# Moving the value projections to another PSUM bank and computing the softmax reciprocals one slot earlier in the hand-synchronised two-layer attention pipeline

A Trainium2 kernel in raw Bass, reviewed for correctness before it was run.

## The reference

~~~python
import numpy as np
import jax
import jax.numpy as jnp
def _softmax(x, axis=-1):
    return jax.nn.softmax(x, axis=axis)
def _gelu(x):
    return jax.nn.gelu(x, approximate=True)
def _silu(x):
    return jax.nn.silu(x)
def _sigmoid(x):
    return jax.nn.sigmoid(x)
def _layernorm(x, axis=-1, eps=1e-05):
    m = jnp.mean(x, axis=axis, keepdims=True)
    v = jnp.var(x, axis=axis, keepdims=True)
    return (x - m) / jnp.sqrt(v + eps)
def _scatter_add(tgt, idx, src, axis=0):
    return tgt.at[idx].add(src)
def _segment_sum(src, seg, n):
    return jax.ops.segment_sum(src, seg, n)
kernel_name = 'mk_adj_preln_d2_adj_r2_e9e8a5'
def setup_inputs(seed: int=0):
    np.random.seed(seed)
    _w = jnp.asarray
    def _rec_inputs():
        import jax
        import jax.numpy as jnp
        _gk = jax.random.key(seed)
        x = 7.34e-05 + 1 * jax.random.normal(jax.random.fold_in(_gk, 1), (64, 128, 256), jnp.float32)
        _a = jax.random.bernoulli(jax.random.fold_in(_gk, 2), 0.0625, (128, 128))
        _a = jnp.logical_or(_a, jnp.swapaxes(_a, -1, -2))
        _a = jnp.logical_or(_a, jnp.eye(128, dtype=bool))
        _af = _a.astype(jnp.float32)
        adj = _af
        return (x, adj)
    x, adj = _rec_inputs()
    def _L0_gnn_setup():
        import jax, jax.numpy as jnp
        import numpy as np
        B, N, D, H = (16, 1025, 256, 8)
        LN_EPS = 1e-05
        def _make_mask(key, n):
            n_proto = n - 1
            adj = jax.random.bernoulli(key, 0.03, (n_proto, n_proto)).astype(jnp.float32)
            adj = jnp.clip(adj + adj.T + jnp.eye(n_proto, dtype=jnp.float32), 0.0, 1.0)
            mask = jnp.zeros((n, n), dtype=jnp.float32)
            mask = mask.at[0, :].set(1.0).at[:, 0].set(1.0)
            mask = mask.at[1:, 1:].set(adj)
            return mask
        key = jax.random.key(seed)
        ks = jax.random.split(key, 7)
        s = 1.0 / np.sqrt(D)
        return {'x': jax.random.normal(ks[0], (B, N, D), dtype=jnp.float32), 'w_qkv': jax.random.uniform(ks[1], (D, 3 * D), dtype=jnp.float32, minval=-s, maxval=s), 'w_proj': jax.random.uniform(ks[2], (D, D), dtype=jnp.float32, minval=-s, maxval=s), 'b_proj': jnp.zeros((D,), dtype=jnp.float32), 'ln_gamma': jnp.ones((D,), dtype=jnp.float32), 'ln_beta': jnp.zeros((D,), dtype=jnp.float32), 'attn_mask': _make_mask(ks[3], N)}
    _L0_gnn_all = _L0_gnn_setup()
    _L0_gnn_in = {k: v for k, v in _L0_gnn_all.items() if k in ('w_qkv', 'w_proj', 'b_proj', 'ln_gamma', 'ln_beta')}
    del _L0_gnn_all
    def _L1_gnn_setup():
        import jax, jax.numpy as jnp
        import numpy as np
        B, N, D, H = (4, 1024, 256, 8)
        HD = D // H
        key = jax.random.key(seed)
        ks = jax.random.split(key, 10)
        x = jax.random.normal(ks[0], (B, N, D), dtype=jnp.float32)
        adj = (jax.random.uniform(ks[1], (N, N)) < 0.1).astype(jnp.float32)
        s = 1.0 / np.sqrt(D)
        Wq = jax.random.normal(ks[2], (D, D), dtype=jnp.float32) * s
        Wk = jax.random.normal(ks[3], (D, D), dtype=jnp.float32) * s
        Wv = jax.random.normal(ks[4], (D, D), dtype=jnp.float32) * s
        Wo = jax.random.normal(ks[5], (D, D), dtype=jnp.float32) * s
        bq = jnp.zeros((D,), jnp.float32)
        bk = jnp.zeros((D,), jnp.float32)
        bv = jnp.zeros((D,), jnp.float32)
        bo = jnp.zeros((D,), jnp.float32)
        return {'x': x, 'adj': adj, 'Wq': Wq, 'bq': bq, 'Wk': Wk, 'bk': bk, 'Wv': Wv, 'bv': bv, 'Wo': Wo, 'bo': bo}
    _L1_gnn_all = _L1_gnn_setup()
    _L1_gnn_in = {k: v for k, v in _L1_gnn_all.items() if k in ('Wq', 'bq', 'Wk', 'bk', 'Wv', 'bv', 'Wo', 'bo')}
    del _L1_gnn_all
    return {'x': x, 'adj': adj, 'L0_gnn_w_qkv': _L0_gnn_in['w_qkv'], 'L0_gnn_w_proj': _L0_gnn_in['w_proj'], 'L0_gnn_b_proj': _L0_gnn_in['b_proj'], 'L0_gnn_ln_gamma': _L0_gnn_in['ln_gamma'], 'L0_gnn_ln_beta': _L0_gnn_in['ln_beta'], 'L1_gnn_Wq': _L1_gnn_in['Wq'], 'L1_gnn_bq': _L1_gnn_in['bq'], 'L1_gnn_Wk': _L1_gnn_in['Wk'], 'L1_gnn_bk': _L1_gnn_in['bk'], 'L1_gnn_Wv': _L1_gnn_in['Wv'], 'L1_gnn_bv': _L1_gnn_in['bv'], 'L1_gnn_Wo': _L1_gnn_in['Wo'], 'L1_gnn_bo': _L1_gnn_in['bo']}
def reference(x, adj, L0_gnn_w_qkv, L0_gnn_w_proj, L0_gnn_b_proj, L0_gnn_ln_gamma, L0_gnn_ln_beta, L1_gnn_Wq, L1_gnn_bq, L1_gnn_Wk, L1_gnn_bk, L1_gnn_Wv, L1_gnn_bv, L1_gnn_Wo, L1_gnn_bo):
    import jax
    import jax.numpy as jnp
    def _L0_gnn_ref(x, w_qkv, w_proj, b_proj, ln_gamma, ln_beta, attn_mask):
        import jax, jax.numpy as jnp
        import numpy as np
        B, N, D, H = (16, 1025, 256, 8)
        LN_EPS = 1e-05
        def _make_mask(key, n):
            n_proto = n - 1
            adj = jax.random.bernoulli(key, 0.03, (n_proto, n_proto)).astype(jnp.float32)
            adj = jnp.clip(adj + adj.T + jnp.eye(n_proto, dtype=jnp.float32), 0.0, 1.0)
            mask = jnp.zeros((n, n), dtype=jnp.float32)
            mask = mask.at[0, :].set(1.0).at[:, 0].set(1.0)
            mask = mask.at[1:, 1:].set(adj)
            return mask
        b, n, d = x.shape
        hd = d // H
        scale = hd ** (-0.5)
        qkv = (x @ w_qkv).reshape(b, n, 3, H, hd).transpose(2, 0, 3, 1, 4)
        q, k, v = (qkv[0], qkv[1], qkv[2])
        attn = jnp.einsum('bhnd,bhmd->bhnm', q, k) * scale
        attn = jnp.where(attn_mask[None, None] == 0, -jnp.inf, attn)
        attn = jax.nn.softmax(attn, axis=-1)
        o = jnp.einsum('bhnm,bhmd->bhnd', attn, v).transpose(0, 2, 1, 3).reshape(b, n, d)
        o = o @ w_proj + b_proj
        mu = jnp.mean(o, axis=-1, keepdims=True)
        var = jnp.mean(jnp.square(o - mu), axis=-1, keepdims=True)
        ln = (o - mu) * jax.lax.rsqrt(var + LN_EPS) * ln_gamma + ln_beta
        return o + ln
    def _L1_gnn_ref(x, adj, Wq, bq, Wk, bk, Wv, bv, Wo, bo):
        import jax, jax.numpy as jnp
        import numpy as np
        B, N, D, H = (4, 1024, 256, 8)
        HD = D // H
        b, n, d = x.shape
        q = (x @ Wq + bq).reshape(b, n, H, HD)
        k = (x @ Wk + bk).reshape(b, n, H, HD)
        v = (x @ Wv + bv).reshape(b, n, H, HD)
        scores = jnp.einsum('bqhd,bkhd->bhqk', q, k) / jnp.sqrt(jnp.float32(HD))
        scores = scores + (1.0 - adj)[None, None, :, :] * -1000000000.0
        attn = jax.nn.softmax(scores, axis=-1)
        out = jnp.einsum('bhqk,bkhd->bqhd', attn, v).reshape(b, n, d)
        return out @ Wo + bo
    h = jnp.maximum(_layernorm(x, axis=-1), 0.0)
    x = x + _L0_gnn_ref(h, L0_gnn_w_qkv, L0_gnn_w_proj, L0_gnn_b_proj, L0_gnn_ln_gamma, L0_gnn_ln_beta, adj)
    h = jnp.maximum(_layernorm(x, axis=-1), 0.0)
    x = x + _L1_gnn_ref(h, adj, L1_gnn_Wq, L1_gnn_bq, L1_gnn_Wk, L1_gnn_bk, L1_gnn_Wv, L1_gnn_bv, L1_gnn_Wo, L1_gnn_bo)
    return x
_drawn_inputs = setup_inputs
def setup_inputs(seed=0):
    import zlib
    import numpy as np
    out = dict(_drawn_inputs(seed))
    spreads = {'L0_gnn_b_proj': (0.0, 0.1),
     'L0_gnn_ln_gamma': (1.0, 0.2),
     'L0_gnn_ln_beta': (0.0, 0.1),
     'L1_gnn_bq': (0.0, 0.8),
     'L1_gnn_bk': (0.0, 0.8),
     'L1_gnn_bv': (0.0, 0.1),
     'L1_gnn_bo': (0.0, 0.1)}
    factors = {'L1_gnn_Wq': 3.035, 'L1_gnn_Wk': 2.884}
    for name, (base, spread) in spreads.items():
        noise = np.random.default_rng([zlib.crc32(name.encode()), seed]).standard_normal(out[name].shape)
        drawn = base * np.exp(spread * noise) if base else spread * noise
        out[name] = jnp.asarray(drawn.astype(out[name].dtype))
    for name, factor in factors.items():
        out[name] = (out[name] * factor).astype(out[name].dtype)
    return out
~~~

## The kernel before

This version passed the check below.

~~~python
import concourse.bass as bass
from concourse import mybir
from contextlib import ExitStack
fp32 = mybir.dt.float32
fp32r = mybir.dt.float32r
ALU = mybir.AluOpType
ACT = mybir.ActivationFunctionType
BATCHES, TOK, D, HEADS = 64, 128, 256, 8
HD = D // HEADS
KC = D // 128
QUADS = 128 // HD
G = 4
GROUPS = BATCHES // G
UNITS = 2 * BATCHES
SLOTS = 8
LN_EPS = 1e-5
SCALE = float(HD) ** -0.5
MASKED_FIRST = 1e30
MASKED_SECOND = 1e9
UNIT_OF_SLOT = [("A", 0), ("A", 1), ("A", 2), ("B", 0), ("A", 3), ("B", 1), ("B", 2), ("B", 3)]
PIECES = [
    ([("QK", "B", 0)], [("V", "B", 0)]),
    ([("QK", "B", 1)], [("V", "B", 1)]),
    ([("QK", "B", 2), ("T", "A", 0), ("T", "A", 1)], [("QK", "B", 3)]),
    ([("V", "B", 2), ("T", "A", 2), ("T", "A", 3)], [("V", "B", 3)]),
    ([("QK", "A", 0)], [("V", "A", 0)]),
    ([("QK", "A", 1)], [("V", "A", 1), ("T", "B", 0), ("T", "B", 1)]),
    ([("QK", "A", 2)], [("V", "A", 2), ("T", "B", 2)]),
    ([("QK", "A", 3)], [("V", "A", 3), ("T", "B", 3)]),
]
NORM_ATTN_SLOTS = (2, 3, 4, 6)
X_BETA_SLOTS = (3, 4, 5, 7)
FIRST_PIECES = [("T", "A", b) for b in range(G)] + [(k, "A", i) for i in range(G) for k in ("QK", "V")]
def wait_apart(engine, semaphore, value, passed):
    engine.wait_ge(semaphore, value)
    engine.sem_inc(passed, 1)
class Pass:
    def __init__(self, g, a=True, b=True, ahead=True):
        self.g, self.a, self.b, self.ahead = g, a, b, ahead
        self.first, self.last = not b, not a
    def active(self, slot):
        return self.a if UNIT_OF_SLOT[slot][0] == "A" else self.b
    def unit(self, slot):
        before = sum(self.active(s) for s in range(slot))
        if self.first:
            return before
        if self.last:
            return UNITS - G + before
        return self.g * SLOTS - G + before
    def pieces(self, slot, half):
        out = []
        for kind, stream, i in PIECES[slot][half]:
            if stream == "A" and self.ahead:
                out.append((kind, stream, i, self.g + 1))
            if stream == "B" and kind == "T" and self.a:
                out.append((kind, stream, i, self.g))
            if stream == "B" and kind != "T" and self.b:
                out.append((kind, stream, i, self.g - 1))
        return out
    def finished(self, slot):
        if slot > 0:
            if not self.active(slot - 1):
                return None
            stream, b = UNIT_OF_SLOT[slot - 1]
            return stream, b, (self.g if stream == "A" else self.g - 1), self.unit(slot - 1)
        if isinstance(self.g, int) and self.g < 2:
            return None
        return "B", G - 1, self.g - 2, self.unit(0) - 1
HEAD_ORDER = [q + QUADS * c for q in range(QUADS) for c in range(KC)]
END = ("B", G - 1, GROUPS - 1, UNITS - 1)
def each_slot(engine, slot_of):
    for slot in range(SLOTS):
        slot_of(Pass(0, b=False), slot)
    slot_of(Pass(1), 0)
    with engine.Fori(1, GROUPS - 1) as g:
        for slot in range(1, SLOTS):
            slot_of(Pass(g), slot)
        slot_of(Pass(g + 1), 0)
    for slot in range(1, SLOTS):
        slot_of(Pass(GROUPS - 1, ahead=False), slot)
    for slot in range(SLOTS):
        slot_of(Pass(GROUPS, a=False, ahead=False), slot)
def unit_of_b(b, group):
    return (group + 1) * SLOTS - G + UNIT_OF_SLOT.index(("B", b))
def gnn_stack_kernel(nc, x, adj, w_qkv, w_proj, b_proj, ln_gamma, ln_beta,
                     Wq, bq, Wk, bk, Wv, bv, Wo, bo, out):
    ctx = ExitStack()
    with ctx:
        def sb(name, shape, dt=fp32):
            return ctx.enter_context(nc.sbuf_tensor(name, shape, dt))
        def bank(name):
            return ctx.enter_context(nc.psum_tensor(name, [128, 512], fp32))
        def sem(name):
            return ctx.enter_context(nc.semaphore(name))
        def per_stream(name):
            return {"A": sem(name + "_a"), "B": sem(name + "_b")}
        w_in = {s: sb(f"w_in_{s}", [128, KC, 3 * D]) for s in "AB"}
        w_hi = {s: sb(f"w_hi_{s}", [128, KC, 3 * D], fp32r) for s in "AB"}
        w_lo = {s: sb(f"w_lo_{s}", [128, KC, 3 * D], fp32r) for s in "AB"}
        w_out = {s: sb(f"w_out_{s}", [128, KC, D]) for s in "AB"}
        adjacency = sb("adjacency", [TOK, TOK])
        penalty = {s: sb(f"penalty_{s}", [TOK, TOK]) for s in "AB"}
        ident = sb("ident", [128, 128])
        gamma_row = sb("gamma_row", [128, D])
        beta_row = sb("beta_row", [128, D])
        bproj_row = sb("bproj_row", [128, D])
        bo_row = sb("bo_row", [128, D])
        bqk_col = sb("bqk_col", [128, 2 * KC])
        bv_col = sb("bv_col", [128, KC])
        bv_wide = sb("bv_wide", [128, KC, 128])
        eps_col = sb("eps_col", [128, G])
        power_col = sb("power_col", [128, G])
        x_in = sb("x_in", [TOK, G, D])
        x_beta = sb("x_beta", [TOK, G, D])
        normed = {s: sb(f"normed_{s}", [TOK, G, D]) for s in "AB"}
        hT_hi = {s: sb(f"hT_hi_{s}", [128, KC, G * TOK], fp32r) for s in "AB"}
        hT_lo = {s: sb(f"hT_lo_{s}", [128, KC, G * TOK], fp32r) for s in "AB"}
        qkT = {s: sb(f"qkT_{s}", [128, 2 * KC, G * TOK]) for s in "AB"}
        v = {s: sb(f"v_{s}", [TOK, G, D]) for s in "AB"}
        attn_out = sb("attn_out", [TOK, G, D])
        attn_ln = sb("attn_ln", [TOK, G, D])
        x_mid = sb("x_mid", [TOK, G, D])
        x_mid_bias = sb("x_mid_bias", [TOK, G, D])
        y = sb("y", [TOK, G, D])
        moments = {s: sb(f"moments_{s}", [TOK, G, 6]) for s in "ABO"}
        mean_var = {s: sb(f"mean_var_{s}", [TOK, G, 2]) for s in "ABO"}
        var_eps = {s: sb(f"var_eps_{s}", [TOK, G]) for s in "ABO"}
        rstd = {s: sb(f"rstd_{s}", [TOK, G]) for s in "ABO"}
        neg_scores = sb("neg_scores", [TOK, HEADS, TOK])
        neg_max = sb("neg_max", [TOK, HEADS])
        probs = sb("probs", [TOK, HEADS, TOK])
        row_sum = sb("row_sum", [TOK, HEADS])
        recip = sb("recip", [TOK, HEADS])
        recip_wide = sb("recip_wide", [TOK, HEADS, HD])
        probsT = sb("probsT", [TOK, HEADS, TOK])
        recipT = sb("recipT", [128, KC, TOK])
        oT = sb("oT", [128, KC, TOK])
        head_bank = [bank(f"head_bank{j}") for j in range(QUADS)]
        half_bank = [bank(f"half_bank{j}") for j in range(2)]
        recip_out_bank = bank("recip_out_bank")
        oT_bank = bank("oT_bank")
        scores_ps = [head_bank[h % QUADS][:, (h // QUADS) * TOK:(h // QUADS + 1) * TOK] for h in range(HEADS)]
        rT_ps, out_ps, oT_ps = recip_out_bank[:, 0:256], recip_out_bank[:, 256:512], oT_bank[:, 0:256]
        s_weights, s_rows, s_adj = sem("weights_loaded"), sem("rows_loaded"), sem("adj_loaded")
        s_load = [sem(f"x_loaded{b}") for b in range(G)]
        s_store = [sem(f"y_stored{b}") for b in range(G)]
        s_pool_const, s_dve_const, s_bias_mm = sem("pool_consts"), sem("dve_consts"), sem("bias_product")
        s_scores, s_pT, s_rT = sem("scores_done"), sem("probsT_halves_done"), sem("recipT_done")
        s_pv, s_out = sem("pv_done"), sem("out_done")
        s_T, s_V, s_QK = per_stream("hT_done"), per_stream("v_done"), per_stream("qk_done")
        s_T_hi, s_T_sb = per_stream("hT_hi_copied"), per_stream("hT_lo_copied")
        s_V_sb, s_QK_sb = per_stream("v_copied"), per_stream("qk_copied")
        s_pT_sb = [sem("probsT_low_copied"), sem("probsT_high_copied")]
        s_rT_sb, s_oT_sb, s_out_read = sem("recipT_copied"), sem("oT_scaled"), sem("out_read")
        s_passed_dve, s_passed_sp = sem("dve_waits_passed"), sem("sp_waits_passed")
        s_negmax, s_exp, s_recip = sem("masked_with_max"), sem("exp_done"), sem("recip_done")
        s_recip_wide = sem("recip_widened")
        s_moments = {s: sem(f"moments_done_{s}") for s in "ABO"}
        s_stats = {s: sem(f"stats_done_{s}") for s in "ABO"}
        s_vareps = {s: sem(f"vareps_done_{s}") for s in "ABO"}
        s_rstd = {s: sem(f"rstd_done_{s}") for s in "ABO"}
        s_norm = {s: sem(f"normed_{s}") for s in "ABO"}
        s_mid_part = sem("x_mid_parts")
        s_mid, s_mid_bias = sem("x_mid_done"), sem("x_mid_bias_done")
        s_xbeta = sem("x_beta_done")
        block = ctx.enter_context(nc.Block())
        DVE_CONSTS = 14
        @block.sync
        def _(sp):
            def load_x(b, group):
                sp.dma_start(x_in[:, b, :], x[group * G + b, :, :]).then_inc(s_load[b], 16)
            for b in range(G):
                load_x(b, 0)
            for b in range(G):
                sp.sem_inc(s_store[b], 16)
            sp.dma_start(w_in["A"][:], w_qkv.rearrange("(c p) n -> p c n", p=128)).then_inc(s_weights, 16)
            sp.dma_start(w_out["A"][:], w_proj.rearrange("(c p) n -> p c n", p=128)).then_inc(s_weights, 16)
            sp.dma_start(adjacency[:], adj).then_inc(s_adj, 16)
            for i, w in enumerate((Wq, Wk, Wv)):
                sp.dma_start(w_in["B"][:, :, i * D:(i + 1) * D],
                             w.rearrange("(c p) n -> p c n", p=128)).then_inc(s_weights, 16)
            sp.dma_start(w_out["B"][:], Wo.rearrange("(c p) n -> p c n", p=128)).then_inc(s_weights, 16)
            for t, row in ((gamma_row, ln_gamma), (beta_row, ln_beta), (bproj_row, b_proj), (bo_row, bo)):
                sp.dma_start(t[:], row.rearrange("(a n) -> a n", a=1).broadcast_to([128, D])).then_inc(s_rows, 16)
            with nc.allow_non_contiguous_dma(reason="bias columns, 256 floats each"):
                for t, col in ((bqk_col[:, 0:KC], bq), (bqk_col[:, KC:2 * KC], bk), (bv_col[:], bv)):
                    sp.dma_start(t, col.rearrange("(c p) -> p c", p=128)).then_inc(s_rows, 16)
            def store(unit):
                if unit is not None and unit[0] == "B":
                    _, b, group, n = unit
                    wait_apart(sp, s_out_read, n + 1, s_passed_sp)
                    sp.dma_start(out[group * G + b, :, :], y[:, b, :]).then_inc(s_store[b], 16)
            def slot_of(p, slot):
                if p.ahead and slot == 1:
                    for b in range(G):
                        wait_apart(sp, s_norm["A"], (p.g + 1) * G, s_passed_sp)
                        wait_apart(sp, s_xbeta, p.g * G + b + 1, s_passed_sp)
                        load_x(b, p.g + 1)
                store(p.finished(slot))
            each_slot(sp, slot_of)
            store(END)
            for b in range(G):
                sp.wait_ge(s_store[b], 16 * (GROUPS + 1))
        @block.gpsimd
        def _(pool):
            nc.gpsimd.memset(ident[:], 0.0).then_inc(s_pool_const, 1)
            nc.gpsimd.memset(eps_col[:], LN_EPS).then_inc(s_pool_const, 1)
            nc.gpsimd.memset(power_col[:], -0.5).then_inc(s_pool_const, 1)
            pool.wait_ge(s_pool_const, 3)
            nc.gpsimd.affine_select(out=ident[:], in_=ident[:], compare_op=ALU.not_equal, fill=1.0, base=0,
                                    pattern=[[-1, 128]], channel_multiplier=1).then_inc(s_pool_const, 1)
            def rstd_of(kind, b0, n, group):
                count = group * (G // n) + b0 // n + 1
                pool.wait_ge(s_stats[kind], group * G + b0 + n)
                nc.gpsimd.tensor_tensor(var_eps[kind][:, b0:b0 + n], mean_var[kind][:, b0:b0 + n, 1],
                                        eps_col[:, 0:n], ALU.add).then_inc(s_vareps[kind], 1)
                pool.wait_ge(s_vareps[kind], count)
                nc.gpsimd.tensor_tensor(rstd[kind][:, b0:b0 + n], var_eps[kind][:, b0:b0 + n],
                                        power_col[:, 0:n], ALU.pow).then_inc(s_rstd[kind], 1)
            def x_beta_of(b, group):
                pool.wait_ge(s_load[b], (group + 1) * 16)
                if not (isinstance(group, int) and group == 0):
                    pool.wait_ge(s_mid, (group - 1) * G + b + 1)
                nc.gpsimd.tensor_tensor(x_beta[:, b, :], x_in[:, b, :], beta_row[:], ALU.add).then_inc(s_xbeta, 1)
            def x_mid_of(b, group):
                done = (group * G + b) * 2
                pool.wait_ge(s_norm["O"], group * G + b + 1)
                nc.gpsimd.tensor_tensor(attn_ln[:, b, :], attn_ln[:, b, :], gamma_row[:],
                                        ALU.mult).then_inc(s_mid_part, 1)
                pool.wait_ge(s_mid_part, done + 1)
                nc.gpsimd.tensor_tensor(attn_out[:, b, :], attn_out[:, b, :], attn_ln[:, b, :],
                                        ALU.add).then_inc(s_mid_part, 1)
                pool.wait_ge(s_mid_part, done + 2)
                pool.wait_ge(s_xbeta, group * G + b + 1)
                nc.gpsimd.tensor_tensor(x_mid[:, b, :], attn_out[:, b, :], x_beta[:, b, :],
                                        ALU.add).then_inc(s_mid, 1)
            def x_mid_bias_of(b, group):
                pool.wait_ge(s_mid, group * G + b + 1)
                if not (isinstance(group, int) and group == 0):
                    pool.wait_ge(s_out_read, unit_of_b(b, group - 1) + 1)
                nc.gpsimd.tensor_tensor(x_mid_bias[:, b, :], x_mid[:, b, :], bo_row[:],
                                        ALU.add).then_inc(s_mid_bias, 1)
            pool.wait_ge(s_rows, 16 * 7)
            for b in range(0, G, 2):
                rstd_of("A", b, 2, 0)
            for b in range(G):
                x_beta_of(b, 0)
            pool.wait_ge(s_dve_const, DVE_CONSTS)
            def slot_of(p, slot):
                if p.a and 4 <= slot:
                    rstd_of("B", slot - 4, 1, p.g)
                if p.ahead and slot in (2, 3):
                    rstd_of("A", 2 * (slot - 2), 2, p.g + 1)
                if p.a and slot in NORM_ATTN_SLOTS:
                    b = NORM_ATTN_SLOTS.index(slot)
                    rstd_of("O", b, 1, p.g)
                    x_mid_of(b, p.g)
                if p.ahead and slot in X_BETA_SLOTS:
                    x_beta_of(X_BETA_SLOTS.index(slot), p.g + 1)
                if slot == 0 and p.b:
                    x_mid_bias_of(2, p.g - 1)
                if slot == 1 and p.b:
                    x_mid_bias_of(3, p.g - 1)
                if slot == 5 and p.a:
                    x_mid_bias_of(0, p.g)
                if slot == 7 and p.a:
                    x_mid_bias_of(1, p.g)
            each_slot(pool, slot_of)
        @block.tensor
        def _(pe):
            copied = {"T": s_T_sb, "V": s_V_sb, "QK": s_QK_sb}
            def transposed_h(stream, b, group, units):
                pe.wait_ge(s_norm[stream], group * G + b + 1)
                if units is not None:
                    pe.wait_ge(s_negmax, units * HEADS)
                for c in range(KC):
                    mm = nc.tensor.transpose(head_bank[b][:, c * 128:(c + 1) * 128],
                                             normed[stream][:, b, c * 128:(c + 1) * 128], ident[:])
                mm.then_inc(s_T[stream], 1)
            def parts(a_hi, a_lo, b_hi, b_lo):
                return (a_hi, b_hi), (a_hi, b_lo), (a_lo, b_hi)
            def values(stream, b, group, bank):
                pe.wait_ge(s_T_sb[stream], group * G + b + 1)
                for t, (h, w) in enumerate(parts(hT_hi[stream], hT_lo[stream], w_hi[stream], w_lo[stream])):
                    for c in range(KC):
                        mm = nc.tensor.matmul(bank[:, 0:D], h[:, c, b * TOK:(b + 1) * TOK], w[:, c, 2 * D:3 * D],
                                              start=(t == 0 and c == 0), stop=(t == 2 and c == KC - 1))
                mm.then_inc(s_V[stream], 1)
            def queries_keys(stream, m, group, bank):
                pe.wait_ge(s_T_sb[stream], (group + 1) * G)
                for t, (h, w) in enumerate(parts(hT_hi[stream], hT_lo[stream], w_hi[stream], w_lo[stream])):
                    for c in range(KC):
                        mm = nc.tensor.matmul(bank[:], w[:, c, m * 128:(m + 1) * 128], h[:, c, :],
                                              start=(t == 0 and c == 0), stop=(t == 2 and c == KC - 1))
                mm.then_inc(s_QK[stream], 1)
            def piece_copied(p, slot, half):
                for kind, stream, i, group in p.pieces(slot, half):
                    if kind != "T":
                        pe.wait_ge(copied[kind][stream], group * G + i + 1)
            def piece_before_copied(p, slot, half):
                if slot > 0:
                    piece_copied(p, slot - 1, half)
                elif p.first or p.last:
                    piece_copied_at_ends(p, half)
                else:
                    pe.wait_ge((s_QK_sb, s_V_sb)[half]["A"], (p.g + 1) * G)
            def piece_copied_at_ends(p, half):
                if p.first:
                    pe.wait_ge((s_QK_sb, s_V_sb)[half]["A"], G)
            def pieces(p, slot, half, done):
                for kind, stream, i, group in p.pieces(slot, half):
                    if kind == "T":
                        transposed_h(stream, i, group, p.unit(slot) + p.active(slot))
                        continue
                    if done is not None:
                        pe.wait_ge(s_pT_sb[half], done[3] + 1)
                    piece_before_copied(p, slot, half)
                    (values if kind == "V" else queries_keys)(stream, i, group, half_bank[half])
            def scores(stream, b, group, n, p, slot):
                if b == 0:
                    pe.wait_ge(s_QK_sb[stream], (group + 1) * G)
                if not (p.first and slot == 0):
                    pe.wait_ge(s_negmax, n * HEADS)
                if slot > 0:
                    transposes = [q for half in range(2) for q in p.pieces(slot - 1, half) if q[0] == "T"]
                    for _, last_stream, last, its_group in transposes[-1:]:
                        pe.wait_ge(s_T_sb[last_stream], its_group * G + last + 1)
                elif not p.first:
                    pe.wait_ge(s_T_sb["B"], p.g * G)
                tokens = slice(b * TOK, (b + 1) * TOK)
                for h in range(HEADS):
                    c, lanes = h // QUADS, slice(HD * (h % QUADS), HD * (h % QUADS + 1))
                    nc.tensor.matmul(scores_ps[h], qkT[stream][lanes, c, tokens],
                                     qkT[stream][lanes, KC + c, tokens],
                                     start=True, stop=True).then_inc(s_scores, 1)
            def transposed_probs(n, p, slot):
                first = p is not None and p.first and slot == 1
                for half in range(2):
                    pe.wait_ge(s_exp, n * HEADS + 4 * (half + 1))
                    if not first:
                        pe.wait_ge(s_pT_sb[half], n)
                    if p is not None:
                        piece_before_copied(p, slot, half)
                    for i in range(4):
                        mm = nc.tensor.transpose(half_bank[half][:, i * TOK:(i + 1) * TOK],
                                                 probs[:, 4 * half + i, :], ident[:])
                    mm.then_inc(s_pT, 1)
                pe.wait_ge(s_recip_wide, n + 1)
                if not first:
                    pe.wait_ge(s_out_read, n)
                for c in range(KC):
                    mm = nc.tensor.transpose(rT_ps[:, c * TOK:(c + 1) * TOK],
                                             recip_wide[:, c * QUADS:(c + 1) * QUADS, :].rearrange("p h d -> p (h d)"),
                                             ident[:])
                mm.then_inc(s_rT, 1)
            def probs_values(stream, b, group, n):
                pe.wait_ge(s_V_sb[stream], group * G + b + 1)
                for half in range(2):
                    pe.wait_ge(s_pT_sb[half], n + 1)
                    if half == 0 and not (isinstance(n, int) and n == 0):
                        pe.wait_ge(s_oT_sb, n)
                    for i in range(4 * half, 4 * half + 4):
                        h = HEAD_ORDER[i]
                        c, lanes = h // QUADS, slice(HD * (h % QUADS), HD * (h % QUADS + 1))
                        mm = nc.tensor.matmul(oT_ps[lanes, c * TOK:(c + 1) * TOK],
                                              v[stream][:, b, h * HD:(h + 1) * HD],
                                              probsT[:, i, :], start=True, stop=True, skip_group_check=True)
                mm.then_inc(s_pv, 1)
            def output(stream, n):
                pe.wait_ge(s_oT_sb, n + 1)
                pe.wait_ge(s_rT_sb, n + 1)
                for c in range(KC):
                    mm = nc.tensor.matmul(out_ps, oT[:, c, :], w_out[stream][:, c, :],
                                          start=(c == 0), stop=(c == KC - 1))
                mm.then_inc(s_out, 1)
            def slot_of(p, slot):
                done = p.finished(slot)
                if done is not None:
                    transposed_probs(done[3], p, slot)
                if p.active(slot):
                    stream, b = UNIT_OF_SLOT[slot]
                    scores(stream, b, p.g if stream == "A" else p.g - 1, p.unit(slot), p, slot)
                if done is not None:
                    probs_values(*done)
                pieces(p, slot, 0, done)
                if done is not None:
                    output(done[0], done[3])
                pieces(p, slot, 1, done)
            pe.wait_ge(s_pool_const, 4)
            pe.wait_ge(s_dve_const, DVE_CONSTS - 1)
            for c in range(KC):
                mm = nc.tensor.matmul(out_ps, bv_wide[:, c, :], w_out["B"][:, c, :], start=(c == 0), stop=(c == KC - 1))
            mm.then_inc(s_bias_mm, 1)
            pe.wait_ge(s_dve_const, DVE_CONSTS)
            for kind, stream, i in FIRST_PIECES:
                if kind == "T":
                    transposed_h(stream, i, 0, None)
                    continue
                if i > 0:
                    pe.wait_ge(copied[kind][stream], i)
                if kind == "QK":
                    queries_keys(stream, i, 0, half_bank[0])
                else:
                    values(stream, i, 0, half_bank[1])
            each_slot(pe, slot_of)
            transposed_probs(END[3], None, None)
            probs_values(*END)
            output(END[0], END[3])
        @block.scalar
        def _(act):
            def copy_piece(kind, stream, i, group, half):
                if kind == "T":
                    act.wait_ge(s_T[stream], group * G + i + 1)
                    nc.scalar.activation(hT_hi[stream][:, :, i * TOK:(i + 1) * TOK],
                                         head_bank[i][:, 0:256].rearrange("p (c t) -> p c t", c=KC),
                                         ACT.Relu).then_inc(s_T_hi[stream], 1)
                if kind == "V":
                    act.wait_ge(s_V[stream], group * G + i + 1)
                    nc.scalar.copy(v[stream][:, i, :], half_bank[half][:, 0:D]).then_inc(s_V_sb[stream], 1)
            def tail(done):
                n = done[3]
                act.wait_ge(s_pT, 2 * n + 1)
                nc.scalar.copy(probsT[:, 0:4, :].rearrange("p h t -> p (h t)"), half_bank[0][:]).then_inc(s_pT_sb[0], 1)
                act.wait_ge(s_rT, n + 1)
                nc.scalar.copy(recipT[:].rearrange("p c t -> p (c t)"), rT_ps).then_inc(s_rT_sb, 1)
            def exps(n):
                for i, h in enumerate(HEAD_ORDER):
                    act.wait_ge(s_negmax, n * HEADS + i + 1)
                    nc.scalar.activation(probs[:, i, :], neg_scores[:, i, :], ACT.Exp, scale=-1.0,
                                         bias=neg_max[:, h:h + 1], accum_out=row_sum[:, h:h + 1]).then_inc(s_exp, 1)
            def slot_of(p, slot):
                done = p.finished(slot)
                if done is not None:
                    tail(done)
                if p.active(slot):
                    exps(p.unit(slot))
                for half in range(2):
                    for q in p.pieces(slot, half):
                        copy_piece(*q, half)
            for q in FIRST_PIECES:
                copy_piece(*q, 0, 1)
            each_slot(act, slot_of)
            tail(END)
        @block.vector
        def _(dve):
            count = [0]
            def const(ins):
                count[0] += 1
                ins.then_inc(s_dve_const, 1)
                dve.wait_ge(s_dve_const, count[0])
            def stats(kind, source, b, group):
                nc.vector.bn_stats(moments[kind][:, b, :], source).then_inc(s_moments[kind], 1)
                wait_apart(dve, s_moments[kind], group * G + b + 1, s_passed_dve)
                nc.vector.bn_aggr(mean_var[kind][:, b, :], moments[kind][:, b, :]).then_inc(s_stats[kind], 1)
            def stats_in(b, group):
                dve.wait_ge(s_load[b], (group + 1) * 16)
                stats("A", x_in[:, b, :], b, group)
            def stats_mid(b, group):
                dve.wait_ge(s_mid, group * G + b + 1)
                stats("B", x_mid[:, b, :], b, group)
            def norm(kind, target, source, b, group):
                nc.vector.tensor_scalar(target[:, b, :], source[:, b, :], mean_var[kind][:, b, 0:1],
                                        rstd[kind][:, b:b + 1], ALU.subtract, ALU.mult).then_inc(s_norm[kind], 1)
            def norm_in(pair, group):
                dve.wait_ge(s_rstd["A"], group * 2 + pair + 1)
                for b in (2 * pair, 2 * pair + 1):
                    norm("A", normed["A"], x_in, b, group)
            def norm_mid(b, group):
                dve.wait_ge(s_rstd["B"], group * G + b + 1)
                norm("B", normed["B"], x_mid, b, group)
            def norm_attn(b, group):
                dve.wait_ge(s_rstd["O"], group * G + b + 1)
                norm("O", attn_ln, attn_out, b, group)
            def recip_of(n):
                dve.wait_ge(s_exp, (n + 1) * HEADS)
                nc.vector.reciprocal(recip[:], row_sum[:]).then_inc(s_recip, 1)
                dve.wait_ge(s_recip, n + 1)
                nc.vector.tensor_copy(recip_wide[:],
                                      recip[:].unsqueeze(2).to_broadcast([TOK, HEADS, HD])).then_inc(s_recip_wide, 1)
            def probsT_high(n):
                dve.wait_ge(s_pT, 2 * n + 2)
                nc.vector.tensor_copy(probsT[:, 4:8, :].rearrange("p h t -> p (h t)"),
                                      half_bank[1][:]).then_inc(s_pT_sb[1], 1)
            def mask_max(stream, n):
                for i, h in enumerate(HEAD_ORDER):
                    if h < QUADS:
                        wait_apart(dve, s_scores, n * HEADS + QUADS + h + 1, s_passed_dve)
                    nc.vector.tensor_tensor_reduce(out=neg_scores[:, i, :], in0=scores_ps[h], in1=penalty[stream][:],
                                                   scale=1.0, scalar=3e38, op0=ALU.add, op1=ALU.min,
                                                   accum_out=neg_max[:, h:h + 1]).then_inc(s_negmax, 1)
            def scale_oT(n):
                dve.wait_ge(s_pv, n + 1)
                dve.wait_ge(s_rT_sb, n + 1)
                nc.vector.tensor_tensor(oT[:].rearrange("p c t -> p (c t)"), oT_ps,
                                        recipT[:].rearrange("p c t -> p (c t)"), ALU.mult).then_inc(s_oT_sb, 1)
            def copy_qk(stream, m, group, half):
                dve.wait_ge(s_QK[stream], group * G + m + 1)
                if stream == "A":
                    nc.vector.tensor_copy(qkT[stream][:, m, :], half_bank[half][:]).then_inc(s_QK_sb[stream], 1)
                else:
                    nc.vector.tensor_scalar(qkT[stream][:, m, :], half_bank[half][:], bqk_col[:, m:m + 1], None,
                                            ALU.add).then_inc(s_QK_sb[stream], 1)
            def hT_rest(stream, b, group):
                dve.wait_ge(s_T_hi[stream], group * G + b + 1)
                tokens = slice(b * TOK, (b + 1) * TOK)
                nc.vector.scalar_tensor_tensor(
                    out=hT_lo[stream][:, :, tokens], in0=head_bank[b][:, 0:256].rearrange("p (c t) -> p c t", c=KC),
                    scalar=0.0, in1=hT_hi[stream][:, :, tokens].bitcast(fp32),
                    op0=ALU.max, op1=ALU.subtract).then_inc(s_T_sb[stream], 1)
            def read_output(done):
                stream, b, group, n = done
                dve.wait_ge(s_out, n + 1)
                if stream == "A":
                    nc.vector.tensor_tensor(attn_out[:, b, :], out_ps, bproj_row[:], ALU.add).then_inc(s_out_read, 1)
                    dve.wait_ge(s_out_read, n + 1)
                    stats("O", attn_out[:, b, :], b, group)
                else:
                    dve.wait_ge(s_mid_bias, group * G + b + 1)
                    dve.wait_ge(s_store[b], 16 * (group + 1))
                    nc.vector.tensor_tensor(y[:, b, :], out_ps, x_mid_bias[:, b, :], ALU.add).then_inc(s_out_read, 1)
            def slot_of(p, slot):
                done = p.finished(slot)
                if done is not None:
                    recip_of(done[3])
                    probsT_high(done[3])
                if p.active(slot):
                    mask_max(UNIT_OF_SLOT[slot][0], p.unit(slot))
                if done is not None:
                    scale_oT(done[3])
                if p.ahead and slot in (2, 3):
                    norm_in(slot - 2, p.g + 1)
                if p.a and slot in NORM_ATTN_SLOTS:
                    norm_attn(NORM_ATTN_SLOTS.index(slot), p.g)
                if p.a and slot >= 4:
                    norm_mid(slot - 4, p.g)
                for q in p.pieces(slot, 0):
                    if q[0] == "QK":
                        copy_qk(*q[1:], 0)
                if done is not None:
                    read_output(done)
                for q in p.pieces(slot, 1):
                    if q[0] == "QK":
                        copy_qk(*q[1:], 1)
                for half in range(2):
                    for q in p.pieces(slot, half):
                        if q[0] == "T":
                            hT_rest(*q[1:])
                if p.ahead and slot in (1, 2):
                    for b in (2 * slot - 2, 2 * slot - 1):
                        stats_in(b, p.g + 1)
                if p.a and slot in (3, 4, 5, 6):
                    stats_mid(slot - 3, p.g)
            for b in range(G):
                stats_in(b, 0)
            dve.wait_ge(s_weights, 16 * 6)
            dve.wait_ge(s_rows, 16 * 7)
            dve.wait_ge(s_adj, 16)
            for s in "AB":
                for c in range(KC):
                    const(nc.vector.tensor_scalar(w_in[s][:, c, 0:D], w_in[s][:, c, 0:D], -SCALE, None, ALU.mult))
            for s in "AB":
                const(nc.vector.tensor_copy(w_hi[s][:], w_in[s][:]))
                const(nc.vector.tensor_tensor(w_lo[s][:], w_in[s][:], w_hi[s][:].bitcast(fp32), ALU.subtract))
            const(nc.vector.tensor_scalar(bqk_col[:, 0:KC], bqk_col[:, 0:KC], -SCALE, None, ALU.mult))
            const(nc.vector.tensor_scalar(penalty["A"][:], adjacency[:], 0.0, MASKED_FIRST, ALU.is_equal, ALU.mult))
            const(nc.vector.tensor_scalar(penalty["B"][:], adjacency[:], -1.0, 1.0, ALU.mult, ALU.add))
            const(nc.vector.tensor_scalar(penalty["B"][:], penalty["B"][:], MASKED_SECOND, None, ALU.mult))
            const(nc.vector.tensor_copy(bv_wide[:], bv_col[:].unsqueeze(2).to_broadcast([128, KC, 128])))
            dve.wait_ge(s_bias_mm, 1)
            const(nc.vector.tensor_tensor(bo_row[:], out_ps, bo_row[:], ALU.add))
            assert count[0] == DVE_CONSTS
            for pair in range(2):
                norm_in(pair, 0)
            for kind, stream, i in FIRST_PIECES:
                if kind == "T":
                    hT_rest(stream, i, 0)
                if kind == "QK":
                    copy_qk(stream, i, 0, 0)
            each_slot(dve, slot_of)
            recip_of(END[3])
            probsT_high(END[3])
            scale_oT(END[3])
            read_output(END)
_INS = ["x", "adj", "L0_gnn_w_qkv", "L0_gnn_w_proj", "L0_gnn_b_proj", "L0_gnn_ln_gamma", "L0_gnn_ln_beta",
        "L1_gnn_Wq", "L1_gnn_bq", "L1_gnn_Wk", "L1_gnn_bk", "L1_gnn_Wv", "L1_gnn_bv", "L1_gnn_Wo", "L1_gnn_bo"]
def kernel(**inputs):
    import numpy as np
    import concourse.bacc as bacc
    from concourse.bass_utils import run_bass_kernel_spmd
    nc = bacc.Bacc("TRN2", target_bir_lowering=False, num_devices=1)
    arrays, args = {}, []
    for name in _INS:
        a = np.ascontiguousarray(inputs[name])
        arrays[f"in_{name}"] = a
        args.append(nc.dram_tensor(f"in_{name}", a.shape, mybir.dt.from_np(a.dtype), kind="ExternalInput").ap())
    args.append(nc.dram_tensor("out_x", (BATCHES, TOK, D), fp32, kind="ExternalOutput").ap())
    gnn_stack_kernel(nc, *args)
    return run_bass_kernel_spmd(nc, [arrays], core_ids=[0]).results[0]["out_x"]
~~~

## The change

The value products of the second half of each slot move from `half_bank[1]` to `oT_bank`, which is idle once the scaled attention output has been read. The probability transposes into `half_bank[1]` then no longer queue behind ScalarE's value copy. VectorE forms the reciprocal of each unit's row sums at the end of that unit's own slot, so that TensorE finds `recip_wide` ready when the next slot begins. The waits that guard each bank are rewritten to go by bank instead of by half.

~~~diff
--- before.py
+++ after.py
@@ -140,8 +140,10 @@
         recip_out_bank = bank("recip_out_bank")
         oT_bank = bank("oT_bank")
         scores_ps = [head_bank[h % QUADS][:, (h // QUADS) * TOK:(h // QUADS + 1) * TOK] for h in range(HEADS)]
         rT_ps, out_ps, oT_ps = recip_out_bank[:, 0:256], recip_out_bank[:, 256:512], oT_bank[:, 0:256]
+        def piece_bank(kind, half):
+            return oT_bank if (kind, half) == ("V", 1) else half_bank[half]
         s_weights, s_rows, s_adj = sem("weights_loaded"), sem("rows_loaded"), sem("adj_loaded")
         s_load = [sem(f"x_loaded{b}") for b in range(G)]
         s_store = [sem(f"y_stored{b}") for b in range(G)]
         s_pool_const, s_dve_const, s_bias_mm = sem("pool_consts"), sem("dve_consts"), sem("bias_product")
@@ -292,31 +294,32 @@
                     for c in range(KC):
                         mm = nc.tensor.matmul(bank[:], w[:, c, m * 128:(m + 1) * 128], h[:, c, :],
                                               start=(t == 0 and c == 0), stop=(t == 2 and c == KC - 1))
                 mm.then_inc(s_QK[stream], 1)
-            def piece_copied(p, slot, half):
-                for kind, stream, i, group in p.pieces(slot, half):
-                    if kind != "T":
-                        pe.wait_ge(copied[kind][stream], group * G + i + 1)
-            def piece_before_copied(p, slot, half):
+            def piece_before_copied(p, slot, bank):
                 if slot > 0:
-                    piece_copied(p, slot - 1, half)
-                elif p.first or p.last:
-                    piece_copied_at_ends(p, half)
-                else:
-                    pe.wait_ge((s_QK_sb, s_V_sb)[half]["A"], (p.g + 1) * G)
-            def piece_copied_at_ends(p, half):
-                if p.first:
-                    pe.wait_ge((s_QK_sb, s_V_sb)[half]["A"], G)
+                    for half in range(2):
+                        for kind, stream, i, group in p.pieces(slot - 1, half):
+                            if kind != "T" and piece_bank(kind, half) is bank:
+                                pe.wait_ge(copied[kind][stream], group * G + i + 1)
+                elif not p.last:
+                    if bank is half_bank[0]:
+                        pe.wait_ge(s_QK_sb["A"], (p.g + 1) * G)
+                    if bank is oT_bank:
+                        pe.wait_ge(s_V_sb["A"], (p.g + 1) * G)
             def pieces(p, slot, half, done):
                 for kind, stream, i, group in p.pieces(slot, half):
                     if kind == "T":
                         transposed_h(stream, i, group, p.unit(slot) + p.active(slot))
                         continue
-                    if done is not None:
+                    bank = piece_bank(kind, half)
+                    if done is not None and bank is not oT_bank:
                         pe.wait_ge(s_pT_sb[half], done[3] + 1)
-                    piece_before_copied(p, slot, half)
-                    (values if kind == "V" else queries_keys)(stream, i, group, half_bank[half])
+                    if done is None:
+                        piece_before_copied(p, slot, bank)
+                        if kind == "V" and slot == 3:
+                            pe.wait_ge(s_V_sb[stream], group * G + 2)
+                    (values if kind == "V" else queries_keys)(stream, i, group, bank)
             def scores(stream, b, group, n, p, slot):
                 if b == 0:
                     pe.wait_ge(s_QK_sb[stream], (group + 1) * G)
                 if not (p.first and slot == 0):
@@ -339,9 +342,9 @@
                     pe.wait_ge(s_exp, n * HEADS + 4 * (half + 1))
                     if not first:
                         pe.wait_ge(s_pT_sb[half], n)
                     if p is not None:
-                        piece_before_copied(p, slot, half)
+                        piece_before_copied(p, slot, half_bank[half])
                     for i in range(4):
                         mm = nc.tensor.transpose(half_bank[half][:, i * TOK:(i + 1) * TOK],
                                                  probs[:, 4 * half + i, :], ident[:])
                     mm.then_inc(s_pT, 1)
@@ -352,10 +355,12 @@
                     mm = nc.tensor.transpose(rT_ps[:, c * TOK:(c + 1) * TOK],
                                              recip_wide[:, c * QUADS:(c + 1) * QUADS, :].rearrange("p h d -> p (h d)"),
                                              ident[:])
                 mm.then_inc(s_rT, 1)
-            def probs_values(stream, b, group, n):
+            def probs_values(stream, b, group, n, p, slot):
                 pe.wait_ge(s_V_sb[stream], group * G + b + 1)
+                if p is not None:
+                    piece_before_copied(p, slot, oT_bank)
                 for half in range(2):
                     pe.wait_ge(s_pT_sb[half], n + 1)
                     if half == 0 and not (isinstance(n, int) and n == 0):
                         pe.wait_ge(s_oT_sb, n)
@@ -380,9 +385,9 @@
                 if p.active(slot):
                     stream, b = UNIT_OF_SLOT[slot]
                     scores(stream, b, p.g if stream == "A" else p.g - 1, p.unit(slot), p, slot)
                 if done is not None:
-                    probs_values(*done)
+                    probs_values(*done, p, slot)
                 pieces(p, slot, 0, done)
                 if done is not None:
                     output(done[0], done[3])
                 pieces(p, slot, 1, done)
@@ -400,12 +405,12 @@
                     pe.wait_ge(copied[kind][stream], i)
                 if kind == "QK":
                     queries_keys(stream, i, 0, half_bank[0])
                 else:
-                    values(stream, i, 0, half_bank[1])
+                    values(stream, i, 0, piece_bank("V", 1))
             each_slot(pe, slot_of)
             transposed_probs(END[3], None, None)
-            probs_values(*END)
+            probs_values(*END, None, None)
             output(END[0], END[3])
         @block.scalar
         def _(act):
             def copy_piece(kind, stream, i, group, half):
@@ -415,9 +420,9 @@
                                          head_bank[i][:, 0:256].rearrange("p (c t) -> p c t", c=KC),
                                          ACT.Relu).then_inc(s_T_hi[stream], 1)
                 if kind == "V":
                     act.wait_ge(s_V[stream], group * G + i + 1)
-                    nc.scalar.copy(v[stream][:, i, :], half_bank[half][:, 0:D]).then_inc(s_V_sb[stream], 1)
+                    nc.scalar.copy(v[stream][:, i, :], piece_bank("V", half)[:, 0:D]).then_inc(s_V_sb[stream], 1)
             def tail(done):
                 n = done[3]
                 act.wait_ge(s_pT, 2 * n + 1)
                 nc.scalar.copy(probsT[:, 0:4, :].rearrange("p h t -> p (h t)"), half_bank[0][:]).then_inc(s_pT_sb[0], 1)
@@ -520,9 +525,8 @@
                     nc.vector.tensor_tensor(y[:, b, :], out_ps, x_mid_bias[:, b, :], ALU.add).then_inc(s_out_read, 1)
             def slot_of(p, slot):
                 done = p.finished(slot)
                 if done is not None:
-                    recip_of(done[3])
                     probsT_high(done[3])
                 if p.active(slot):
                     mask_max(UNIT_OF_SLOT[slot][0], p.unit(slot))
                 if done is not None:
@@ -537,8 +541,10 @@
                     if q[0] == "QK":
                         copy_qk(*q[1:], 0)
                 if done is not None:
                     read_output(done)
+                if p.active(slot):
+                    recip_of(p.unit(slot))
                 for q in p.pieces(slot, 1):
                     if q[0] == "QK":
                         copy_qk(*q[1:], 1)
                 for half in range(2):
@@ -576,9 +582,8 @@
                     hT_rest(stream, i, 0)
                 if kind == "QK":
                     copy_qk(stream, i, 0, 0)
             each_slot(dve, slot_of)
-            recip_of(END[3])
             probsT_high(END[3])
             scale_oT(END[3])
             read_output(END)
 _INS = ["x", "adj", "L0_gnn_w_qkv", "L0_gnn_w_proj", "L0_gnn_b_proj", "L0_gnn_ln_gamma", "L0_gnn_ln_beta",
~~~

## The check

The check is the build for the chip, then a run in the instruction-level simulator with its race detector on. The run must end, and the outputs must be finite and agree with the reference within bounds. The ways it can end:

A. it passes
B. a data race: two accesses to the same memory (SBUF, PSUM or DRAM) that nothing orders, a PSUM bank conflict among them
C. a semaphore race: a wait that different increments can meet, or an increment or clear that is not ordered with a wait and can change what the wait sees
D. deadlock or hang: instructions wait on each other for ever, whether the build finds the cycle, the simulator stops, or the run times out
E. NaN or inf turns up in an output or on the way
F. wrong values: finite, but they differ from the reference by more than the check allows
G. a read of memory that was never written or still holds another tile's data, or an access out of bounds
H. the build refuses the kernel: no space, an operand or instruction that the hardware rules do not allow, or a check of the builder such as low-precision accumulation
I. the chip stops the program with an error

## The review, before the run

**`oT_bank`, now shared by V products and PV products (most risk).** Both use columns 0:256. Four hand-overs are checked here.
- ScalarE's V copy, then the next PV. `probs_values` calls `piece_before_copied(p, slot, oT_bank)`. At slot 5 of group g this waits for `s_V_sb["A"]` at 4(g+1)+1, which is V A0. At slot 0 of `Pass(g+1)` it waits for 4(g+2), which is V A3 of group g+1.
- PV, then VectorE's read, by `s_pv`.
- VectorE's read, then V. Half 1 follows `output`, which waits `s_oT_sb >= n + 1`.
- V, then V with no unit between (`done is None`): first pass slots 6 and 7, `Pass(1)` slot 0, last pass slots 1 and 3. Slots 6, 7 and 1 wait for the previous slot's V. `Pass(1)` slot 0 waits for `s_V_sb["A"] >= 8`. In last pass slot 3, slot 2 holds no V, so the added `group * G + 2` covers V B1.

At slot 3 of ordinary passes, V B1 was already waited for by slot 2's PV.

The first PV (slot 1, unit 0) finds no pieces in slot 0. V A3 of `FIRST_PIECES` is copied by ScalarE before its exps, and TensorE has passed `s_exp >= 8`. The old bank relied on the same order.

**`half_bank[0]` and `half_bank[1]`.** Dropping `piece_before_copied` from `pieces` when `done` exists is safe. `transposed_probs` waited for the same bank earlier in the slot, and `s_pT_sb[half] >= done + 1` follows.
- QK B3 (slot 2, half 1) is the only piece left in `half_bank[1]`; slot 3's transposes wait for it.
- In the last pass slot 3 has no `done`, so slot 4's transposes do not wait for QK B3 by bank. `scores` of B0 in slot 3 waits `s_QK_sb["B"] >= 64`, which closes this.
- V B2 stays in `half_bank[0]`, and slot 4 waits for it.
- `p.last` slot 0 needs no wait, because `Pass(15, ahead=False)` issues no A products.

**Moved `recip_of`.** It runs once per active slot, so units 0 to 127 each get one call, 127 in slot 7 of the last pass. Removing the `END` call is right.
- `row_sum`: exps(n+1) need `s_negmax` from mask_max(n+1), after reciprocal(n).
- `recip_wide`: overwritten after `scale_oT(n-1)` waited `s_rT_sb >= n`, so TensorE has finished reading it. In slots without `done`, the previous unit ended earlier.
- `neg_scores` and `neg_max`: mask_max(n+1) still follows a wait for all exps(n).

**Ordering that `s_recip_wide` used to imply.** It no longer says that VectorE finished slot n's `hT_rest` and second-half `copy_qk`. TensorE's conflicting writes have their own waits: `scores` waits for the last T's `s_T_sb`, the transposes for `s_QK_sb`. `recipT` and the shared `recip_out_bank` are still guarded by `s_out_read >= n`.

**Deadlock.** In slot n, VectorE waits for exps(n). ScalarE reaches them after tail(n-1), which needs recip_wide(n-1), made in slot n-1, and s_negmax(n), made earlier in slot n. Nothing points forward. V B3's copy needs TensorE's `output`, which needs `scale_oT`, placed before `recip_of`.

**PSUM bits.** The Trainium skill's PSUM page says a first matmul clears the bits of the bank in the quadrants it writes, not the data. The six V matmuls run without a PV between them, and each PV opens and closes its own group, so no open sum is cut.

**Shapes and names.** ScalarE reads `piece_bank("V", half)[:, 0:D]`, the bank TensorE wrote, for V B2 (half 0) and `FIRST_PIECES` (half 1) too. The `is` comparisons test the same handles. The removed helpers have no callers left. Arithmetic is unchanged.

**Least trusted place:** the boundary slots without `done`, above all last pass slots 2 and 3, with slot 4 after them, where the guards come from different lines. Numbers close each.

A 0.87, B 0.05, C 0.01, D 0.03, E 0.005, F 0.015, G 0.01, H 0.01, I 0.00

Forecast: A

## The result

The version passed the check.

## An earlier try

An earlier version of this change failed with a data race:

~~~text
PsumBankConflict: PSUM bank conflict (core 0): PE WRITE(oT_bank) and the earlier Activation READ(oT_bank) both use PSUM bank 7, partitions 0-31, and nothing orders them: the earlier instruction is Activation instruction #1494 and engine PE is only synchronized with Activation instructions through #1493. Two engines may not access one 2048-byte PSUM bank within the same 32-partition quadrant at the same time, reads included and whether or not their bytes overlap (here partitions 0-127 on Activation and 0-127 on PE): the bank is one single-ported RAM per partition and the hardware does not arbitrate. On trn2 the NEFF runs to completion and NRT reports TRAINIUM_NC_ERROR_TYPE_PSUM_COLLISION (NRT_EXEC_COMPLETED_WITH_ERR, code 1004), a colliding read can return corrupted data and a colliding Activation or DVE write is mostly dropped; measured for every pairing of a PE write, an Activation read or write and a DVE read or write in one block, clean across quadrants and across banks. Order the two with a semaphore wait, or put them on different banks. (neuron-cc's scheduler fences such pairs, in a pass concourse does not run; Tile serializes the accesses to each PSUM bank.)
[cut]
~~~

From that version to this one:

~~~diff
--- before.py
+++ after.py
@@ -316,6 +316,8 @@
                         pe.wait_ge(s_pT_sb[half], done[3] + 1)
                     if done is None:
                         piece_before_copied(p, slot, bank)
+                        if kind == "V" and slot == 3:
+                            pe.wait_ge(s_V_sb[stream], group * G + 2)
                     (values if kind == "V" else queries_keys)(stream, i, group, bank)
             def scores(stream, b, group, n, p, slot):
                 if b == 0:
~~~

## Which parts matter

Each of these was run through the same check:

- the change without its part at lines 419 to 524 (from `nc.scalar.copy(v[stream][:, i, :], half_bank[half][:, 0:D]).then_inc(s`) of the kernel before: read memory that it had not written, or went out of bounds ("RuntimeError: Attempt to read data for psum tensor half_bank1 (id: 6) accessed memory that's uninitialized")

## Why

**The boundary slot that decided it.** An earlier try failed on exactly one hand-over of `oT_bank`. It differs from this version only by `if kind == "V" and slot == 3:` and `pe.wait_ge(s_V_sb[stream], group * G + 2)`.

In the last pass only slots 3, 5, 6 and 7 hold units. `finished` returns `None` in slots 1, 2 and 3, so no PV product and no `output` stands between V B1 (slot 1) and V B3 (slot 3). Both go to `oT_bank`. `piece_before_copied` looks only at `p.pieces(slot - 1, half)`. For slot 3 that is slot 2, which holds QK B2 and QK B3 and no V.

TensorE therefore knew that V B0 had been copied, from slot 1's wait, but not V B1. The tool reported a TensorE write to `oT_bank` against an Activation read, with TensorE synchronised one instruction short. The added wait asks for 15 * 4 + 2 = 62, which counts V B1's copy. V B2 in slot 3 takes the same wait without need, and harmlessly.

Other waits do not help there. `scores` in slot 3 waits for `s_QK_sb["B"]` at 64, but VectorE raises that semaphore and does not wait for the V copies.

**Ordinary slots.** A V product of half 1 comes after `output`, whose `pe.wait_ge(s_oT_sb, n + 1)` says that VectorE has read the PV product. The next PV goes through `piece_before_copied(p, slot, oT_bank)`. It is further held by `pe.wait_ge(s_pT_sb[half], n + 1)`: for half 0, ScalarE raises that semaphore in `tail`, after the previous slot's V copy in its own order. The new call may thus be redundant in such slots; leaving it out was not run.

**First pass.** Slots 6 and 7 wait for the previous slot's V, and `Pass(1)` slot 0 waits for `s_V_sb["A"]` at 8. Slot 4 also has no finished unit, and slot 3 holds no V. Its V A0 is covered because slot 3's `output` already waited for `s_oT_sb` at 3.

**Writer and reader must move together.** ScalarE now copies from `piece_bank("V", half)[:, 0:D]`. A run without the part at lines 419 to 524 stopped on an uninitialised read of `half_bank1`. In `FIRST_PIECES` TensorE writes V to `oT_bank` and QK to `half_bank[0]`, so a copy from `half_bank[1]` would read a bank that nothing has written. That part also contains the removal of `recip_of(done[3])`. The run stopped on the read, so it says nothing about that removal.

**The probability banks.** `pieces` no longer waits on earlier pieces when `done` exists. `transposed_probs` has already made that wait for `half_bank[half]` in the same slot, and `s_pT_sb[half]` at `done[3] + 1` covers the copy out. In last-pass slot 4 the transposes into `half_bank[1]` have no bank wait for QK B3; slot 3's `scores` closes that with 64.

**The reciprocal.** `recip_of(p.unit(slot))` runs once per unit, so the counts `n + 1` on `s_recip` and `s_recip_wide` still hold. `recip_wide` is overwritten only after `scale_oT(n-1)` has waited for `s_rT_sb` at n, which follows TensorE's read. `row_sum` is rewritten by exps that need the next `mask_max`, which VectorE issues after the reciprocal.

**Not settled.** Only one of the new waits was shown to be needed. The other guards, and the reciprocal's new place, are supported by the pass and by reading; no run removed them.

## On a chip

A pass shows order and values in the simulator; no time was shown, so it is open whether the freed bank and the earlier reciprocal make the kernel faster on a chip. By the Trainium skill's PSUM page a missed hand-over on a shared bank can surface there as error status 1004, and wrong data is possible even where no error is raised, so agreement on a chip still rests on every bank wait being complete.

## The review in hindsight

The forecast was right. The step that decided it is "In last pass slot 3, slot 2 holds no V, so the added `group * G + 2` covers V B1." It found the place where looking back a single slot is not enough and no other wait closes the gap, and the earlier try failed with a race on that bank. Naming the boundary slots without `done` as least trusted was also right.

One small gap remains. The third hand-over says that half 1 follows `output`, but does not name the first pass's slot 4, where V A0 is written with no `output` in that slot. Slot 3's `output` closes it through `s_oT_sb` at 3, but the review did not work that out.

## What to carry to other kernels

When a PSUM buffer moves to a bank that another product uses, list every pair of neighbouring users of that bank, including the slots of the first and last pass where the usual consumer does not run. A guard that looks back one step misses a user two steps back; here that left TensorE's write unordered with ScalarE's read until a wait was added. Move the writer and the reader together, because a reader left on the old bank reads memory that nobody has written, as the run here did, or another product's data.
